# A change to a kernel

A Trainium2 kernel in raw Bass. Each change is traced through the code before it is run; then its result is given, and at the end why.

## The inputs

From the reference program:

~~~python
kernel_name = 'mk_decoder_preln_d2_seqx_r8_617a9c'
~~~

The reference program's inputs, by name, type and shape:

~~~text
x: float32 [8, 256, 128]
ctx_1024: float32 [8, 256, 128]
mask_SxS2_ik0: int32 [256, 256]
L0_attn_A_real: float32 [128]
L0_attn_A_imag: float32 [128]
L0_attn_B: float32 [128, 128]
L0_attn_C: float32 [128, 128]
L0_xattn_Wq: float32 [128, 128]
L0_xattn_bq: float32 [128]
L0_xattn_Wk: float32 [128, 128]
L0_xattn_bk: float32 [128]
L0_xattn_Wv: float32 [128, 128]
L0_xattn_bv: float32 [128]
L0_xattn_Wo: float32 [128, 128]
L0_xattn_bo: float32 [128]
L0_ffn_Wg: float32 [128, 128]
L0_ffn_bg: float32 [128]
L0_ffn_We: float32 [8, 128, 128]
L0_ffn_be: float32 [8, 128]
L1_attn_bv_q: float32 [128]
L1_attn_bv_k: float32 [128]
L1_attn_bv_v: float32 [128]
L1_xattn_Wq: float32 [128, 128]
L1_xattn_bq: float32 [128]
L1_xattn_Wk: float32 [128, 128]
L1_xattn_bk: float32 [128]
L1_xattn_Wv: float32 [128, 128]
L1_xattn_bv: float32 [128]
L1_xattn_Wo: float32 [128, 128]
L1_xattn_bo: float32 [128]
L1_ffn_Wg: float32 [8, 128]
L1_ffn_W1: float32 [8, 256, 128]
L1_ffn_W2: float32 [8, 128, 256]
L1_ffn_W3: float32 [8, 256, 128]
~~~

## The kernel

This version passes the check below. Parts that the changes do not touch are left out, as marked.

~~~python
from contextlib import ExitStack
import concourse.bass as bass
from concourse import mybir
ALU = mybir.AluOpType
ACT = mybir.ActivationFunctionType
AX = mybir.AxisListType
F32 = mybir.dt.float32
BF16 = mybir.dt.bfloat16
I32 = mybir.dt.int32
P = 128
B, S, D = 8, 256, 128
NT = B * S // P
H, HD = 16, 8
E = 8
HID = 256
CAP = B * S // E
# ... lines 17 to 23 left out
SLOT = 16
SLOTS = 2 * B
NTILE = SLOT * SLOTS
LEAD = 24
AT = dict(
# ... lines 29 to 35 left out
    ff_norm=33, ff_apply=35, ff_turn=38, ff_copy=38, ff_logit=41, ff_lcopy=40, ff_max=42, ff_exp=43, ff_hot=43,
    ff_inv=45, ff_hturn=44, ff_hcopy=44, ff_hstore=48, ff_hload=52, ff_mask0=53, ff_mask1=57, ff_mask2=61, ff_mask3=63,
    ff_expert0=64, ff_expert1=64, ff_relu=65, ff_add=64, ff_stats=66,
# ... lines 39 to 45 stand in the diff
            ff_turn=(0, 0), ff_logit=(2, 1), ff_hturn=(2, 0), ff_expert=(0, 1),
            sg_turn=(2, 0), sg_score=(1, None), sg_out=(1, 1), mask=(2, None))
FIRST, END = -60, NTILE + 40
NSSM, NQ, NFF, NSG, NQ1, NMOE = range(6)
NORMS = 6
EARLY = dict(ssm=(0, 8, 4), ctx=(0, 8, 4), k=(0, 5, 4), q=(0, 8, 4))
def due(step, first, count):
    i, left = divmod(step - first, SLOT)
# ... lines 54 to 60 left out
def decoder(nc, a, out):
    ctx = ExitStack()
    with ctx:
        def sb(name, shape, dt=F32):
            return ctx.enter_context(nc.sbuf_tensor(name, shape, dt))
        def sem(name):
            return ctx.enter_context(nc.semaphore(name))
# ... lines 68 to 71 left out
        score_ps = [bank(f"score_ps{i}") for i in range(2)]
        st_ps = [bank(f"st_ps{i}") for i in range(2)]
        pv_ps = bank("pv_ps")
        work_ps = [bank(f"work_ps{i}") for i in range(3)]
        lane_ps, o_ps, t_ps = work_ps[0:2], pv_ps, work_ps[2]
        quad_ps = [o_ps, t_ps]
# ... lines 78 to 91 stand in the diff
        blockf = sb("blockf", [P, P])
        emask = sb("emask", [P, E])
# ... lines 94 to 103 left out
        CQ, CK, CAR, CAI, CSQ, CSK, CV = 0, 2, 4, 5, 6, 7, 8
        sgn = sb("sgn", [P, 4])
        svb = sb("svb", [P, P])
        wg_pad = sb("wg_pad", [P, 248])
# ... lines 108 to 113 left out
        t1, t2 = sb("t1", [P, S]), sb("t2", [P, S])
# ... lines 115 to 117 left out
        z6 = sb("z6", [P, NT, D])
# ... lines 119 to 133 left out
        kraw, qraw = ring("kraw", 2, [P, S]), ring("qraw", 2, [P, S])
# ... lines 135 to 177 left out
        zT6 = oT_all[:, :, :].rearrange("p a (b n) -> p (a b) n", n=P)
        xgT = z_all[:, :, :].rearrange("p a (b n) -> p (a b) n", n=P)
        xg = probs_all[:, 16:24, :].rearrange("p a (b n) -> p (a b) n", n=P)
# ... lines 181 to 200 stand in the diff
        nm8 = sb("nm8", [P, E])
        rs8 = sb("rs8", [P, E])
# ... lines 203 to 205 left out
        def dram(name, shape, dt):
            return nc.dram_tensor(name, shape, dt, kind="Internal").ap()
# ... lines 208 to 214 stand in the diff
        pool_const, pool_step, pool_late = sem("pool_const"), sem("pool_step"), sem("pool_late")
        act_setup, setup_ps, setup_act = sem("act_setup"), sem("setup_ps"), sem("setup_act")
# ... lines 217 to 223 left out
        z_ready = [sem(f"z_ready{i}") for i in range(NORMS)]
# ... lines 225 to 236 left out
        s_psum, s_maxed = sem("s_psum"), sem("s_maxed")
        m_split, mT_psum, m_copied = sem("m_split"), sem("mT_psum"), sem("m_copied")
        m_neg, emx_ready, em_ready = sem("m_neg"), sem("emx_ready"), sem("em_ready")
        st_psum, exp_done = sem("st_psum"), sem("exp_done")
# ... lines 241 to 248 left out
        tanh_done, aw_ready = sem("tanh_done"), sem("aw_ready")
        rows_out = sem("rows_out")
# ... lines 251 to 261 stand in the diff
        up_psum, tanh1_done, hT_ready = sem("up_psum"), sem("tanh1_done"), sem("hT_ready")
        down_psum, y_ready = sem("down_psum"), sem("y_ready")
# ... lines 264 to 272 left out
        SCORE_AT = tuple((pair, qt) for pair in range(8) for qt in range(2))
        def spot(item):
            i, half_ = SPOT[item]
# ... lines 276 to 287 left out
        turn_moe = []
        for src, dst in ((w1n, w1T), (w3n, w3T)):
            turn_moe += [([src[:, i, :] for i in range(4 * j, 4 * j + 4)], dst[:, 4 * j:4 * j + 4, :]) for j in range(4)]
        turn_moe += [([w2n[:, 2 * j + i // 2, P * (i % 2):P * (i % 2) + P] for i in range(4)],
# ... lines 292 to 299 stand in the diff
            return a[n].rearrange("(n o) -> n o", o=1)
        N_SMALL = 13
        @block.sync
        def _(sp):
# ... lines 304 to 315 left out
            sp.dma_start(x_all[:, 2:NT, :], a["x"][1:B].rearrange("b (t p) d -> p (b t) d", p=P)).then_inc(ld_x, 16)
# ... lines 317 to 325 left out
            def store_parts(src_parts, scr, plan, stored):
                slot = 0
                for run in plan:
                    n = len(run)
                    src = src_parts[:, run[0]:run[0] + 1, :].to_broadcast([P, n, S]) if run[0] == run[-1] else \
                        src_parts[:, 0:n, :]
                    sp.dma_start(scr[slot:slot + n].rearrange("s p n -> p s n"), src).then_inc(stored, 16)
# ... lines 333 to 368 left out
            for step in range(FIRST, END):
# ... lines 370 to 390 left out
                if step == AT["moe_load"]:
# ... lines 392 to 394 left out
                    sp.dma_start(w1n[:, :, :], a["L1_ffn_W1"].rearrange("e (t p) c -> p (e t) c", p=P)).then_inc(ld_moe, 16)
                    sp.dma_start(w3n[:, :, :], a["L1_ffn_W3"].rearrange("e (t p) c -> p (e t) c", p=P)).then_inc(ld_moe, 16)
                    sp.dma_start(w2n[:, :, :], a["L1_ffn_W2"].rearrange("e c h -> c e h")).then_inc(ld_moe, 16)
# ... lines 398 to 408 stand in the diff
        def _(pool):
            n = [0]
            def step_(ins):
                n[0] += 1
                ins.then_inc(pool_step, 1)
                pool.wait_ge(pool_step, n[0])
            ts, tt = pool.tensor_scalar, pool.tensor_tensor
            step_(pool.memset(ident[:, :], 0.0))
            step_(pool.affine_select(out=ident[:, :], in_=ident[:, :], compare_op=ALU.not_equal, fill=1.0,
                                     base=0, pattern=[[-1, P]], channel_multiplier=1))
# ... lines 419 to 421 left out
            pool.memset(wg_pad[:, :], 0.0).then_inc(pool_const, 1)
# ... lines 423 to 438 left out
            pool.memset(stk_f[96:128, 0:24 * P], 1.0 + 0x3F80 / float(2 ** 23)).then_inc(pool_const, 1)
            pool.wait_ge(pool_const, 3)
            def constants():
                pool.iota(iota_rev[:, :], pattern=[[-1, P]], base=P, channel_multiplier=0,
                          allow_small_or_imprecise_dtypes=True)
                step_(pool.memset(halfmask[:, :], 0.5))
                for c in (0, 256):
                    ins = pool.affine_select(out=halfmask[:, c:c + P], in_=halfmask[:, c:c + P], compare_op=ALU.is_ge,
                                             fill=0.0, base=0, pattern=[[1, P]], channel_multiplier=-1)
# ... lines 448 to 460 stand in the diff
                                             base=-E * i, pattern=[[-1, E]], channel_multiplier=1))
                step_(pool.tensor_copy(below[:, :].rearrange("p (c e) -> p c e", e=E),
                                       emask[:, :].unsqueeze(1).to_broadcast([P, NT, E])))
                pool.tensor_copy(blockf[:, :], below[:, :])
                step_(pool.tensor_copy(blockb[:, :], below[:, :]))
                pool.affine_select(out=below[:, :].rearrange("p (c e) -> p c e", e=E),
                                   in_=below[:, :].rearrange("p (c e) -> p c e", e=E), compare_op=ALU.is_gt,
                                   fill=0.0, base=0, pattern=[[E, NT], [0, E]], channel_multiplier=-1
# ... lines 469 to 475 left out
            def decayed(b):
                pool.wait_ge(scan_done, b + 1)
                tt(ha[b % 2][:, 0, :], ga[b % 2][:, 0, :], t1[:, :], ALU.mult)
                tt(ha[b % 2][:, 1, :], ga[b % 2][:, 1, :], t2[:, :], ALU.mult).then_inc(h_ready, 1)
            def split(src, parts, done):
# ... lines 481 to 483 left out
                tt(parts[:, 2, :], rest[:, :], parts[:, 1, :], ALU.subtract).then_inc(done, 1)
# ... lines 485 to 492 left out
            def split_max(k):
                pool.wait_ge(s_maxed, SLOT * (k + 1))
# ... lines 495 to 502 left out
                tt(part(2), rest_, part(1), ALU.subtract).then_inc(m_split, 1)
            def masked_part(b):
# ... lines 505 to 507 left out
                tt(em[b % 2][:, :, :, :], mvx[b % 2][:, :, :, :],
                   emx[b % 2][:, :, :].unsqueeze(3).to_broadcast([P, 2, H, 9]), ALU.mult).then_inc(em_ready, 1)
            def add_experts(b):
                pool.wait_ge(relu_done, b + 1)
                tt(xs(b), xs(b), ytmp[b % 2][:, :, :], ALU.add).then_inc(x_ready[NFF], 1)
            def sign_norm(b):
# ... lines 514 to 521 left out
                ins.then_inc(z_ready[NSG], 1)
                pool.wait_ge(z_ready[NSG], b + 1)
# ... lines 524 to 557 left out
            def gather(u):
                pool.indirect_dma_start(out=xg[:, u, :], out_offset=None, in_=zrows[:, :],
                                        in_offset=bass.IndirectOffsetOnAxis(ap=ids[:, u:u + 1], axis=0)
                                        ).then_inc(gathered[u if u < 2 else u // 2 + 1], 16)
            def scatter(u):
                pool.wait_ge(y_ready, u + 1)
                wait(pool, scattered, 32 * (u // 2))
                pool.indirect_dma_start(out=out.rearrange("b s d -> (b s) d"),
                                        out_offset=bass.IndirectOffsetOnAxis(ap=ids[:, u:u + 1], axis=0),
# ... lines 567 to 577 stand in the diff
                scatter(2 * e)
                scatter(2 * e + 1)
# ... lines 580 to 583 left out
        def _(act):
            def copy(o, i):
                return act.activation(o, i, ACT.Copy)
# ... lines 587 to 594 left out
            def turned(i):
                act.wait_ge(setup_ps, i + 1)
                n = len(turn[i][0]) * P
                src, dst = banks[i][:, 0:n].rearrange("p (k n) -> p k n", n=P), turn[i][1]
                if i == 1:
                    src = src.rearrange("p k (h d) -> p k h d", d=HD)
                    dst = dst.rearrange("p k (d h) -> p k h d", d=HD)
                copy(dst, src).then_inc(setup_act, 1)
# ... lines 603 to 607 left out
            act.activation(svs, svrow, ACT.Sign).then_inc(act_setup, 1)
            turned(2)
            def norm_apply(i, b, o):
# ... lines 611 to 614 left out
                ins.then_inc(z_ready[i], 1)
            def z_turned(i, b, o, ps):
                act.wait_ge(zT_psum[i], b + 1)
                copy(o, ps).then_inc(zT_ready[i], 1)
            def context_turned(b):
                act.wait_ge(ctxT_psum, b + 1)
                copy(ctxT[:, b, :], spot("ctx_turn")).then_inc(ctxT_ready, 1)
            def keys(k):
                act.wait_ge(kv_psum, k + 1)
                wait(act, k_split, k - 1)
                act.activation(kraw[k % 2][:, :], spot("kv_mm")[:, 0:S], ACT.Identity,
                               bias=cols[:, CK + k // B:CK + k // B + 1]).then_inc(k_raw, 1)
# ... lines 627 to 629 left out
            def masked_values(b):
                act.wait_ge(mv_psum, b + 1)
                wait(act, em_ready, b - 1)
                copy(mvx[b % 2][:, :, :, :], spot("mv_mm")[:, 0:2 * H * 9]).then_inc(mv_ready, 1)
            def queries(k):
                act.wait_ge(q_psum, k + 1)
                wait(act, q_split, k - 1)
                act.activation(qraw[k % 2][:, :], spot("q_mm"), ACT.Identity,
                               bias=cols[:, CQ + k // B:CQ + k // B + 1]).then_inc(q_raw, 1)
            def maxima_turned(k):
# ... lines 640 to 642 left out
                copy(mT[k % 2][:, :], spot("max_turn")[0:48, :]).then_inc(m_copied, 1)
# ... lines 644 to 646 left out
            def exps(n):
# ... lines 648 to 650 left out
                act.activation(probs[n % 12][:, :, :], st_ps[n % 2][:, :], ACT.Exp, scale=SCALE).then_inc(exp_done, 1)
            def evacuate(n):
                act.wait_ge(pv_done, 2 * n + 2)
                copy(oT_all[:, n % 8, :], pv_ps[:, 0:S]).then_inc(o_evac, 1)
            def attention_turned(k):
# ... lines 656 to 658 left out
                copy(attT[k % 2][:, :], spot("att_turn")).then_inc(attT_ready, 1)
            def logits(b):
                act.wait_ge(lg_psum, b + 1)
                wait(act, hot_ready, b - 1)
                copy(lexp[b % 2][:, :, :], spot("ff_logit")).then_inc(lg_copied, 1)
            def logit_exps(b):
                act.wait_ge(lg_max, b + 1)
                wait(act, lg_exp, b)
                for t in range(2):
                    ins = act.activation(ejunk[:, t, :], lexp[b % 2][:, t, :], ACT.Exp,
                                         bias=lmax[b % 2][:, 2 + t:3 + t], accum_out=lmax[b % 2][:, 4 + t:5 + t])
                ins.then_inc(lg_exp, 1)
            def hot_turned(b):
# ... lines 672 to 675 left out
                copy(hotTb[b % 2][:, :], spot("ff_hturn")[0:E, :]).then_inc(hotT_ready, 1)
# ... lines 677 to 684 left out
            def signs(b):
                act.wait_ge(zT_psum[NSG], b + 1)
                wait(act, sg_psum, b - 1)
                act.activation(kb[b % 2][:, :], spot("sg_turn"), ACT.Sign)
                act.activation(qb[b % 2][:, :], spot("sg_turn"), ACT.Sign, scale=sgn[:, 2:3]).then_inc(zT_ready[NSG], 1)
            def tanhs(b):
                act.wait_ge(sg_psum, b + 1)
# ... lines 692 to 697 stand in the diff
                if 0 <= step < NTILE:
                    exps(step)
# ... lines 700 to 746 left out
                for b in due(step, AT["sg_sign"], B):
                    signs(b)
                for b in due(step, AT["sg_tanh"], B):
# ... lines 750 to 763 stand in the diff
                act.wait_ge(xgT_psum, u + 1)
                copy(xgT[:, u, :], lane_ps[u % 2][:, 0:P]).then_inc(xgT_ready, 1)
            def gated(u):
# ... lines 767 to 769 left out
                act.activation(act1[u % 2], score_ps[u % 2][:, 0:S], ACT.Tanh, scale=0.5).then_inc(tanh1_done, 1)
# ... lines 771 to 778 left out
        def _(pe):
            mm = nc.tensor.matmul
            tr = nc.tensor.transpose
# ... lines 782 to 806 left out
            def z_turn(i, b, z, item):
                pe.wait_ge(z_ready[i], b + 1)
# ... lines 809 to 812 left out
            def drive(b):
                pe.wait_ge(zT_ready[NSSM], b + 1)
                ps = take("ssm_drive", wa_ready, b + 1)
                mm(ps[:, :], wT[:, SB, :], zT_ssm[b % 2], start=True, stop=True).then_inc(w_psum, 1)
# ... lines 817 to 849 left out
            def queries(k):
# ... lines 851 to 853 left out
                mm(ps[:, :], wT[:, WQ + l, :], zT_q[k % 2], start=True, stop=True).then_inc(q_psum, 1)
            def score_tile(n):
# ... lines 856 to 858 left out
                wait(pe, s_maxed, n - 1)
                pair, qt = SCORE_AT[u]
# ... lines 861 to 871 left out
            def st_bias(n):
                wait(pe, exp_done, n - 1)
                mm(st_ps[n % 2][:, :], identb[:, :], mbias[:, n % 2, :].unsqueeze(1).to_broadcast([P, 2, S]),
                   start=True, stop=False)
            def st_tile(n):
# ... lines 877 to 881 left out
                if not masked:
                    wait(pe, exp_done, n - 1)
# ... lines 884 to 888 left out
            def values(n):
                k, q = divmod(n, NQUAD)
                o, i = divmod(q, 2)
                pe.wait_ge(exp_done, 4 * n + 4)
# ... lines 893 to 943 left out
            def hot_turn(b):
                pe.wait_ge(hot_ready, b + 1)
                ps = take("ff_hturn", hotT_ready, b + 1)
                for t in range(2):
                    ins = tr(ps[0:E, P * t:P * t + P], hot[b % 2][:, t, :], ident[:, :])
                ins.then_inc(hotT_psum, 1)
            def experts(b, t):
                ps = take("ff_expert", relu_done, b + 1) if t == 0 else spot("ff_expert")
                y = ps[:, P * t:P * t + P]
                mm(y, hotT[b % 2][:, P * t:P * t + P], b_exp[:, :], start=True, stop=False)
# ... lines 954 to 959 stand in the diff
                mm(ps[:, 0:S], kb[b % 2][:, 0:P], qb[b % 2][:, :], start=True, stop=True)
                mm(ps[:, S:S + P], kb[b % 2][:, P:S], qb[b % 2][:, P:S], start=True, stop=True).then_inc(sg_psum, 1)
            def sign_out(b):
# ... lines 963 to 965 left out
                mm(ps[:, 0:P], w[:, 0:P], v[:, 0, :], start=True, stop=True)
                mm(ps[:, P:2 * P], w[:, P:S], v[:, 0, :], start=True, stop=False)
                mm(ps[:, P:2 * P], w[:, S:384], v[:, 1, :], start=False, stop=True).then_inc(y_psum[NSG], 1)
            for step in range(FIRST, END):
# ... lines 970 to 1018 left out
                    z_turn(NSG, b, z_sg[b % 2], "sg_turn")
                for b in due(step, AT["sg_score"], B):
# ... lines 1021 to 1053 stand in the diff
            pe.wait_ge(pick_ready, 4)
            mm(t_ps[:, 152:153], below[:, :], cum[:, P - 1:P], start=True, stop=True)
            mm(t_ps[:, 160:160 + E], ones[:, :], g[:, 24:24 + E], start=True, stop=True).then_inc(pick_psum, 1)
# ... lines 1057 to 1068 stand in the diff
                    pe.wait_ge(y_ready, u - 1)
                for t in range(2):
                    ins = mm(quad_ps[u % 2][:, 0:P], hT[u % 2][:, t, :], w2T[:, 2 * (u // 2) + t, :],
                             start=(t == 0), stop=(t == 1))
                ins.then_inc(down_psum, 1)
            pe.wait_ge(moe_wT, len(turn_moe))
            def turn_in(u):
# ... lines 1076 to 1081 left out
                tr(lane_ps[u % 2][:, 0:P], xg[:, u, :], ident[:, :]).then_inc(xgT_psum, 1)
# ... lines 1083 to 1102 left out
        def _(dve):
            n = [0]
            def link(ins):
                n[0] += 1
                ins.then_inc(dve_chain, 1)
                dve.wait_ge(dve_chain, n[0])
            ts, tt, stt = dve.tensor_scalar, dve.tensor_tensor, dve.scalar_tensor_tensor
# ... lines 1110 to 1137 left out
            tt(v[M2], v[T1_], v[Z0], ALU.add).then_inc(tab_sq, 1)
# ... lines 1139 to 1169 left out
            def small_weights():
# ... lines 1171 to 1182 left out
                tt(row_parts[:, 2, :, :], row_rest, row_parts[:, 1, :, :], ALU.subtract).then_inc(rows_split, 1)
# ... lines 1184 to 1186 left out
            def mask_bias():
# ... lines 1188 to 1190 left out
                ts(mbias[:, :, :], turned, -1.0, -BIG, ALU.add, ALU.mult).then_inc(mbias_ready, 1)
# ... lines 1192 to 1201 left out
            def residual(i, b, ps):
                dve.wait_ge(y_psum[i], b + 1)
                tt(xs(b), xs(b), ps.rearrange("p (t d) -> p t d", t=2), ALU.add).then_inc(x_ready[i], 1)
# ... lines 1205 to 1207 left out
            def maximum(m):
                k, u = divmod(m, SLOT)
                pair, qt = SCORE_AT[u]
# ... lines 1211 to 1214 left out
                if k < B:
                    dve.tensor_reduce(mx[k % 2][:, qt, 2 * pair:2 * pair + 2], s2, AX.X, ALU.max).then_inc(s_maxed, 1)
                else:
# ... lines 1218 to 1221 left out
                    ins.then_inc(s_maxed, 1)
            def masked_max(b):
                k = B + b
                dve.wait_ge(s_maxed, SLOT * (k + 1))
                wait(dve, em_ready, b - 1)
                ts(emx[b % 2][:, :, :], mx[k % 2][:, :, :], -SCALE, -1.0e-9, ALU.mult, ALU.min).then_inc(m_neg, 1)
            def normalise(k):
# ... lines 1229 to 1239 left out
                tt(a4, t4[:, :, :, 0:HD], r4.unsqueeze(3).to_broadcast([P, 16, 2, HD]), ALU.mult).then_inc(norm_done, 1)
# ... lines 1241 to 1250 left out
            def one_hot(b):
# ... lines 1252 to 1255 left out
                dve.tensor_reduce(hot[b % 2][:, :, :], lhit[:, :, :].rearrange("p t (g e) -> p t e g", e=E),
                                  AX.X, ALU.max).then_inc(hot_ready, 1)
# ... lines 1258 to 1267 left out
            for step in range(FIRST, END):
# ... lines 1269 to 1311 left out
                for b in due(step, AT["sg_add"], B):
                    residual(NSG, b, spot("sg_out"))
# ... lines 1314 to 1357 stand in the diff
            link(dve.tensor_copy(g[:, 5:6], t_ps[:, 148:149]))
            link(ts(cum[:, :], cum[:, :], g[:, 5:6], g[:, 4:5], ALU.add, ALU.is_le))
            link(tt(eq[:, :], eq[:, :], cum[:, :], ALU.mult))
            link(tt(sel[:, :], sel[:, :], eq[:, :], ALU.add))
            dve.wait_ge(gate_exp, 1)
            dve.tensor_tensor_scan(cum[:, :], ones[:, :], sel[:, :], 0.0, ALU.mult, ALU.add)
            link(dve.tensor_tensor_reduce(eq[:, :], ex[:, :], sel[:, :], 1.0, 0.0, ALU.mult, ALU.add, g[:, 22:23]))
            ts(g[:, 24:24 + E], emask[:, :], g[:, 22:23], None, ALU.mult).then_inc(pick_ready, 1)
            dve.wait_ge(pick_psum, 5)
            dve.reciprocal(rs8[:, :], t_ps[:, 160:160 + E])
            link(dve.tensor_copy(g[:, 6:7], t_ps[:, 152:153]))
            link(stt(pos[:, :], cum[:, :], g[:, 6:7], sel[:, :], ALU.add, ALU.mult))
            ts(pos[:, :], pos[:, :], -1.0, None, ALU.add).then_inc(pick_ready, 1)
            dve.wait_ge(pick_psum, 6)
            link(dve.tensor_copy(slot_i[:, :], t_ps[:, 256:384]))
            ts(high_i[:, :], slot_i[:, :], 4, None, ALU.arith_shift_right)
# ... lines 1374 to 1390 stand in the diff
                dve.wait_ge(wslot_ready, u + 1)
                if e >= 2:
# ... lines 1393 to 1395 left out
            for u in range(UNITS):
                dve.wait_ge(ws_psum, u + 1)
                ts(wlog[:, u:u + 1], lane_ps[u % 2][:, S:S + 1], nm8[:, u // 2:u // 2 + 1], None,
                   ALU.add).then_inc(ws_added, 1)
# ... lines 1400 to 1429 left out
~~~

## The check

Each version is built for the chip and then run in the instruction-level simulator with its race detector on. The run must end, and the outputs must be finite and agree with the reference within bounds. A version can fail by a data race, a semaphore race, a deadlock, NaN or inf, wrong values, a read of memory that it has not written, or a refusal by the build. The simulator fills memory that was never written with NaN and refuses most reads of bytes that still belong to an earlier tile. The race detector takes semaphore waits and drains, with what follows from them, as order. Queue order serves between TensorE's matmuls and transposes, except in the row-tile case below; on another engine it does not order a compute instruction's write after an earlier compute instruction's read, whatever the distance. It also counts as data races, when nothing orders them, two engines on one PSUM bank and 32-partition quadrant, reads included; two matmuls from different row tiles of one tiling mode into one bank and quadrant; and two Pool instructions in which different Q7 cores both read or both write the same 16 partitions, the cores being counted from each operand's start partition. A wait on an engine's compute instruction covers its earlier compute instructions. Most reads of SBUF or PSUM bytes last written under another tensor's name are refused, padding included.

## Change 1, to the kernel above

~~~diff
--- before.py
+++ after.py
@@ -39,7 +39,9 @@
     sg_norm=66, sg_turn=74, sg_sign=74, sg_score=76, sg_tanh=77, sg_weight=77, sg_out=83, sg_add=83, sg_stats=85,
     moe_norm=158, moe_apply=165,
     small_read=-52, rows_store=-30, mask_bits=26, mask_turn=32, mask_bias=35,
-    constants=-20, constants_moe=206, moe_load=216,
+    constants=-20, constants_moe=246, moe_load=216,
+    gate_turn0=262, gate_turn1=263, gate_turn2=267, gate_turn3=268,
+    gate_copy0=263, gate_copy1=264, gate_copy2=268, gate_copy3=269,
 )
 SPOT = dict(q_turn=(1, 0), q_mm=(0, 0), max_turn=(0, 0), out_turn=(2, None), att_turn=(0, 0), att_proj=(0, 1),
             ssm_turn=(0, 0), ssm_drive=(1, 0), ssm_read=(1, 1), ctx_turn=(1, 0), kv_mm=(1, None), mv_mm=(0, None),
@@ -78,14 +80,17 @@
         banks = score_ps + st_ps
         def turn_bank(i):
             return (lane_ps + score_ps)[i % 4]
+        GATE = ((range(0, 4), score_ps[0]), (range(4, 8), score_ps[1]), (range(8, 12), st_ps[0]),
+                (range(12, 14), st_ps[1]), (range(14, 16), score_ps[0]))
         ident = sb("ident", [P, P])
         identb = sb("identb", [P, P], BF16)
         ones = sb("ones", [P, P])
         iota_rev = sb("iota_rev", [P, P])
-        iota16 = sb("iota16", [P, 16])
         tokp = sb("tokp", [P, 2])
-        tilec = sb("tilec", [P, NT])
-        digits = sb("digits", [P, 3], I32)
+        tilen = sb("tilen", [P, P])
+        tileb = sb("tileb", [P, P], BF16)
+        signed, room, first = sb("signed", [P, 6]), sb("room", [P, 6]), sb("first", [P, 6])
+        stride, offset = sb("stride", [P, 6, 6]), sb("offset", [P, 6, 6])
         halfmask = sb("halfmask", [P, 384])
         blockb = sb("blockb", [P, P], BF16)
         below = sb("below", [P, P])
@@ -181,20 +186,23 @@
         sc, ex, eq, cum = er[:, 0:P], er[:, P:S], ei[:, 0:P], ei[:, P:S]
         sel, pos = t1[:, 0:P], t1[:, P:S]
         g = sb("g", [P, 64])
-        uthr = sb("uthr", [P, 12], I32)
-        V, DB, F, NF = uthr[:, 0:1], uthr[:, 1:2], uthr[:, 2:5], uthr[:, 5:8]
-        shifted = sb("shifted", [P, 16, 3], I32)
-        cntb = sb("cntb", [P, 4], BF16)
-        cand = [eq, cum, sel]
+        found, tried, base = sb("found", [P, 1]), sb("tried", [P, 6]), sb("base", [P, 6])
+        cntb = sb("cntb", [P, 6], BF16)
+        cand = [eq, cum, sel, pos]
+        upper, lower = kraw[0][:, 0:P], kraw[0][:, P:S]
+        whole, parts_i = kraw[1][:, 0:P], kraw[1][:, P:S].bitcast(I32)
+        key_i, scandj = qraw[0][:, 0:P].bitcast(I32), [qraw[1][:, 0:P], qraw[1][:, P:S]]
         m8 = zT_all[0:1, 7, :]
         probs_b = probs_all[:, :, :].rearrange("p a n -> p (a n)").bitcast(BF16)
-        hot_high = probs_b[:, 0:P * 16].rearrange("p (n k) -> p n k", k=16)
-        hot_low = probs_b[:, P * 16:2 * P * 16].rearrange("p (n k) -> p n k", k=16)
-        place = probs_b[:, 2 * P * 16:4 * P * 16].rearrange("p (v n k) -> p v n k", v=2, k=16)
+        hot_high = probs_b[:, 0:P * 16].rearrange("p (c k e) -> p c k e", c=NT, e=E)
+        hot_low = probs_b[:, P * 16:2 * P * 16].rearrange("p (k n) -> p k n", k=16)
+        place = probs_b[:, 2 * P * 16:4 * P * 16].rearrange("p (v k n) -> p v k n", v=2, k=16)
         slot_i, high_i = ei[:, 0:P].bitcast(I32), t2[:, P:S].bitcast(I32)
-        high_f, low_f = t2[:, 0:P], t1[:, P:S]
-        idpair = sb("idpair", [16, 32 * E])
-        idrows = sb("idrows", [16, E, 16], I32)
+        high_f, low_f = (v_.bitcast(BF16)[:, 0:P] for v_ in (t2[:, 0:P], t1[:, P:S]))
+        idpair = sb("idpair", [P, 2, 16, E], BF16)
+        spread = sb("spread", [P, 2, P], BF16)
+        lowmask = sb("lowmask", [P, 16])
+        idspread, idsum = sb("idspread", [P, 4, 16, E]), sb("idsum", [P, 2, 2, E])
         ids = sb("ids", [P, 2 * E], I32)
         wslot = sb("wslot", [P, 2 * E])
         wlog = sb("wlog", [P, 2 * E])
@@ -208,7 +216,6 @@
         kscr = [dram(f"kscr{i}", (SPLITS, P, S), BF16) for i in range(3)]
         qscr = [dram(f"qscr{i}", (SPLITS, P, S), BF16) for i in range(3)]
         hotscr = [dram(f"hotscr{i}", (E, S), BF16) for i in range(2)]
-        idscr = dram("idscr", (E, CAP), I32)
         zrows = dram("zrows", (B * S, D), F32)
         ld_tab, ld_x0, ld_ssm, ld_qk, ld_vo = sem("ld_tab"), sem("ld_x0"), sem("ld_ssm"), sem("ld_qk"), sem("ld_vo")
         ld_small, ld_x, ld_ff, ld_moe = sem("ld_small"), sem("ld_x"), sem("ld_ff"), sem("ld_moe")
@@ -251,11 +258,11 @@
         zT6_psum, zT6_ready = sem("zT6_psum"), sem("zT6_ready")
         pick_ready, pick_psum = sem("pick_ready"), sem("pick_psum")
         nm_ready, gate_exp = sem("nm_ready"), sem("gate_exp")
-        cnt_ready, tot_psum = sem("cnt_ready"), sem("tot_psum")
+        try_ready, cnt_ready, sign_ready, tot_psum = sem("try_ready"), sem("cnt_ready"), sem("sign_ready"), sem("tot_psum")
         moe_turned, moe_wT = sem("moe_turned"), sem("moe_wT")
         hot_low_ready = sem("hot_low_ready")
-        hot_tiles, id_psum, idrows_ready = sem("hot_tiles"), sem("id_psum"), sem("idrows_ready")
-        ids_stored, ids_ready = sem("ids_stored"), sem("ids_ready")
+        hot_tiles, id_psum, idpair_ready = sem("hot_tiles"), sem("id_psum"), sem("idpair_ready")
+        idspread_psum, ids_ready = sem("idspread_psum"), sem("ids_ready")
         ws_added = sem("ws_added")
         gathered = [sem(f"gathered{i}") for i in range(E + 1)]
         xgT_psum, xgT_ready, ws_psum, wslot_ready = sem("xgT_psum"), sem("xgT_ready"), sem("ws_psum"), sem("wslot_ready")
@@ -292,8 +299,11 @@
                       w2T[:, 4 * j:4 * j + 4, :]) for j in range(4)]
         UNITS = 2 * E
         AHEAD = 7
-        TP = 9
-        DIGITS = [(b, 2) for b in range(29, 0, -2)] + [(0, 1)]
+        TP = 4
+        STRIDES = [7 ** i for i in range(5, -1, -1)]
+        SIGNS = (1.0, 1.0, 1.0, 1.0, -1.0, -1.0)
+        NTRY, NVEC = len(SIGNS), 4
+        NSTEP = 2 * len(STRIDES)
         def row_of(n):
             return a[n].rearrange("(o n) -> o n", o=1)
         def col_of(n):
@@ -398,11 +408,6 @@
             sp.wait_ge(z_ready[NMOE], B)
             sp.dma_start(zrows.rearrange("(t p) d -> p t d", p=P), z6[:, :, :]).then_inc(rows_out, 16)
             sp.dma_start(out.rearrange("b (t p) d -> p (b t) d", p=P), x_all[:, :, :]).then_inc(rows_out, 16)
-            sp.wait_ge(idrows_ready, 1)
-            sp.dma_start(idscr.rearrange("e (h l) -> h e l", l=16), idrows[:, :, :]).then_inc(ids_stored, 16)
-            sp.wait_ge(ids_stored, 16)
-            sp.dma_start(ids[:, :].rearrange("p (e i) -> p e i", i=2), idscr.rearrange("e (p i) -> p e i", i=2)
-                         ).then_inc(ids_ready, 16)
             sp.wait_ge(rows_out, 32)
             sp.wait_ge(scattered, 16 * UNITS)
         @block.gpsimd
@@ -448,13 +453,26 @@
                 ins.then_inc(pool_late, 1)
                 pool.wait_ge(pool_late, 1)
             def constants_moe():
-                pool.iota(iota16[:, :], pattern=[[1, 16]], base=0, channel_multiplier=0,
-                          allow_small_or_imprecise_dtypes=True)
                 pool.iota(tokp[:, :], pattern=[[0, 2]], base=0, channel_multiplier=1,
                           allow_small_or_imprecise_dtypes=True)
-                pool.iota(tilec[:, :], pattern=[[1, NT]], base=0, channel_multiplier=0,
-                          allow_small_or_imprecise_dtypes=True)
-                pool.iota(digits[:, :], pattern=[[1, 3]], base=1, channel_multiplier=0)
+                step_(pool.iota(tilen[:, :].rearrange("p (c e) -> p c e", e=E), pattern=[[1, NT], [0, E]], base=0,
+                                channel_multiplier=0, allow_small_or_imprecise_dtypes=True))
+                pool.tensor_copy(tileb[:, :], tilen[:, :])
+                step_(pool.memset(spread[:, :, :], 1.0))
+                v_ = spread[:, :, :].rearrange("p u (g l) -> p u g l", l=16)
+                step_(pool.affine_select(out=v_, in_=v_, compare_op=ALU.is_ge, fill=0.0, base=0,
+                                         pattern=[[-64, 2], [-8, 8], [0, 16]], channel_multiplier=1))
+                step_(pool.affine_select(out=v_, in_=v_, compare_op=ALU.is_ge, fill=0.0, base=7,
+                                         pattern=[[64, 2], [8, 8], [0, 16]], channel_multiplier=-1))
+                for j, sign_ in enumerate(SIGNS):
+                    pool.memset(room[:, j:j + 1], CAP - 0.5 if sign_ > 0 else 2 * CAP - B * S - 1.0)
+                    pool.memset(signed[:, j:j + 1], sign_)
+                    for i, d in enumerate(STRIDES):
+                        off = (j + 1) * d if sign_ > 0 else 0.5 - (j + 1) * d
+                        pool.memset(offset[:, i, j:j + 1], off)
+                        pool.memset(stride[:, i, j:j + 1], sign_ * d)
+                        if i == 0:
+                            pool.memset(first[:, j:j + 1], off - sign_ * 2.0 ** 15)
                 step_(pool.memset(emask[:, :], 0.0))
                 for i in range(NT):
                     step_(pool.affine_select(out=emask[:, :], in_=emask[:, :], compare_op=ALU.not_equal, fill=1.0,
@@ -567,11 +585,10 @@
                                         in_=ysc[u // 2 % 2][:, u % 2, :], in_offset=None, compute_op=ALU.add,
                                         ).then_inc(scattered, 16)
             pool.wait_ge(hot_low_ready, 1)
-            tt(place[:, 1, 0:E * TP, :].rearrange("p (c e) k -> p c (e k)", e=E),
-               hot_low[:, 0:E * TP, :].rearrange("p (c e) k -> p c (e k)", e=E),
-               tilec[:, 0:TP].unsqueeze(2).to_broadcast([P, TP, E * 16]), ALU.mult).then_inc(hot_tiles, 1)
+            tt(place[:, 1, 0:TP, :], hot_low[:, 0:TP, :], tileb[:, :].unsqueeze(1).to_broadcast([P, TP, P]),
+               ALU.mult).then_inc(hot_tiles, 1)
             pool.wait_ge(rows_out, 32)
-            pool.wait_ge(ids_ready, 16)
+            pool.wait_ge(ids_ready, 1)
             for u in range(AHEAD):
                 gather(u)
             for e in range(E):
@@ -692,6 +709,10 @@
                 wait(act, y_psum[NSG], b - 1)
                 act.activation(aw[b % 2][:, :], spot("sg_score")[:, 0:384], ACT.Tanh,
                                scale=2.0 / float(D) ** 0.5).then_inc(tanh_done, 1)
+            def gate_copy(j):
+                act.wait_ge(zT6_psum, j + 1)
+                tiles, ps = GATE[j]
+                copy(zT6[:, tiles.start:tiles.stop, :], ps[:, 0:P * len(tiles)]).then_inc(zT6_ready, 1)
             for step in range(FIRST, END):
                 if step == 0:
                     act.wait_ge(rows_ld, 48)
@@ -750,14 +771,23 @@
                     tanhs(b)
                 for b in due(step, AT["moe_apply"], B):
                     norm_apply(NMOE, b, z6s(b))
-            for j in range(4):
-                act.wait_ge(zT6_psum, j + 1)
-                copy(zT6[:, 4 * j:4 * j + 4, :], banks[j][:, :]).then_inc(zT6_ready, 1)
+                for j in range(4):
+                    if step == AT[f"gate_copy{j}"]:
+                        gate_copy(j)
+            gate_copy(4)
+            for n in range(NSTEP):
+                key, k = (upper, whole)[n // len(STRIDES)], n % len(STRIDES)
+                f = tried if k > 0 else (first, offset[:, 0, :])[n // len(STRIDES)]
+                act.wait_ge(try_ready, n + 1)
+                with nc.allow_low_precision(reason="a sum of 128 signs is a whole number of at most 8 bits"):
+                    for j in range(NVEC, NTRY):
+                        ins = act.activation(scandj[j - NVEC], key, ACT.Sign, bias=f[:, j:j + 1],
+                                             accum_out=cntb[:, j:j + 1])
+                ins.then_inc(sign_ready, 1)
+                act.wait_ge(moe_turned, n + 1)
+                copy(turn_moe[n][1], turn_bank(n)[:, :].rearrange("p (k n) -> p k n", n=P)).then_inc(moe_wT, 1)
             act.wait_ge(nm_ready, 1)
             act.activation(ex[:, :], sc[:, :], ACT.Exp, bias=g[:, 2:3]).then_inc(gate_exp, 1)
-            for i in range(len(turn_moe)):
-                act.wait_ge(moe_turned, i + 1)
-                copy(turn_moe[i][1], turn_bank(i)[:, :].rearrange("p (k n) -> p k n", n=P)).then_inc(moe_wT, 1)
             act.wait_ge(hot_low_ready, 1)
             act.activation(place[:, 0, :, :], hot_low, ACT.Copy, scale=tokp[:, 0:1]).then_inc(hot_tiles, 1)
             def turned_in(u):
@@ -954,6 +984,24 @@
                 for e in range(E):
                     ins = mm(y, zm[:, e, P * t:P * t + P], w_exp[:, e, :], start=False, stop=(e == E - 1))
                 ins.then_inc(y_psum[NFF], 1)
+            def gate_turn(j):
+                tiles, ps = GATE[j]
+                pe.wait_ge(z_ready[NMOE], tiles.stop // 2)
+                if j == 0:
+                    pe.wait_ge(s_maxed, NTILE)
+                if j == 2:
+                    pe.wait_ge(exp_done, NTILE)
+                if j == 4:
+                    pe.wait_ge(zT6_ready, 1)
+                for k, c in enumerate(tiles):
+                    ins = tr(ps[:, P * k:P * k + P], z6[:, c, :], ident[:, :])
+                ins.then_inc(zT6_psum, 1)
+            def gate_scores(j):
+                pe.wait_ge(zT6_ready, j + 1)
+                for c in GATE[j][0]:
+                    ins = mm(o_ps[:, 0:P], wg_pad[:, 120 - E * c:248 - E * c], zT6[:, c, :], start=(c == 0),
+                             stop=(c == NT - 1))
+                return ins
             def sign_scores(b):
                 pe.wait_ge(zT_ready[NSG], b + 1)
                 ps = take("sg_score", tanh_done, b + 1)
@@ -1021,33 +1069,31 @@
                     sign_scores(b)
                 for b in due(step, AT["sg_out"], B):
                     sign_out(b)
-            pe.wait_ge(z_ready[NMOE], B)
+                for j in range(4):
+                    if step == AT[f"gate_turn{j}"]:
+                        gate_turn(j)
+            for j in range(4):
+                gate_scores(j)
+            gate_turn(4)
+            gate_scores(4).then_inc(pick_psum, 1)
+            pe.wait_ge(ld_moe, 48)
             pe.wait_ge(pool_late, 2)
-            for j in range(4):
-                for k in range(4):
-                    ins = tr(banks[j][:, P * k:P * k + P], z6[:, 4 * j + k, :], ident[:, :])
-                ins.then_inc(zT6_psum, 1)
-            for c in range(NT):
-                if c % 4 == 0:
-                    pe.wait_ge(zT6_ready, c // 4 + 1)
-                ins = mm(o_ps[:, 0:P], wg_pad[:, 120 - E * c:248 - E * c], zT6[:, c, :], start=(c == 0), stop=(c == NT - 1))
-            ins.then_inc(pick_psum, 1)
-            pe.wait_ge(pick_ready, 1)
-            tr(t_ps[0:1, 0:P], g[:, 0:1], ident[:, :]).then_inc(pick_psum, 1)
-            pe.wait_ge(pick_ready, 2)
-            mm(t_ps[:, 128:129], m8[0:1, P:2 * P], ones[0:1, 0:1], start=True, stop=True)
-            mm(t_ps[:, 136:136 + E], ones[0:1, :], m8[0:1, P:P + E], start=True, stop=True).then_inc(pick_psum, 1)
-            pe.wait_ge(ld_moe, 48)
-            for step_ in range(1 + len(DIGITS)):
-                n = 1 if step_ == 0 else 2 ** DIGITS[step_ - 1][1] - 1
-                pe.wait_ge(cnt_ready, step_ + 1)
-                mm(o_ps[:, 256:256 + n], blockb[:, :], cntb[:, 0:n], start=True, stop=True).then_inc(tot_psum, 1)
-                if step_ < len(turn_moe):
-                    if step_ >= 4:
-                        pe.wait_ge(moe_wT, step_ - 3)
-                    for k, src in enumerate(turn_moe[step_][0]):
-                        ins = tr(turn_bank(step_)[:, P * k:P * k + P], src, ident[:, :])
-                    ins.then_inc(moe_turned, 1)
+            for n in range(NSTEP):
+                if n >= 4:
+                    pe.wait_ge(moe_wT, n - 3)
+                for k, src in enumerate(turn_moe[n][0]):
+                    ins = tr(turn_bank(n)[:, P * k:P * k + P], src, ident[:, :])
+                ins.then_inc(moe_turned, 1)
+                pe.wait_ge(cnt_ready, n + 1)
+                pe.wait_ge(sign_ready, n + 1)
+                mm(o_ps[:, 256:256 + NTRY], blockb[:, :], cntb[:, :], start=True, stop=True).then_inc(tot_psum, 1)
+                if n == 0:
+                    pe.wait_ge(pick_ready, 1)
+                    tr(t_ps[0:1, 0:P], g[:, 0:1], ident[:, :]).then_inc(pick_psum, 1)
+                if n == 2:
+                    pe.wait_ge(pick_ready, 2)
+                    mm(t_ps[:, 128:129], m8[0:1, P:2 * P], ones[0:1, 0:1], start=True, stop=True)
+                    mm(t_ps[:, 136:136 + E], ones[0:1, :], m8[0:1, P:P + E], start=True, stop=True).then_inc(pick_psum, 1)
             pe.wait_ge(pick_ready, 3)
             mm(t_ps[:, 144:145], blockf[:, :], g[:, 20:21], start=True, stop=True)
             mm(t_ps[:, 148:149], below[:, :], cum[:, P - 1:P], start=True, stop=True).then_inc(pick_psum, 1)
@@ -1057,12 +1103,14 @@
             pe.wait_ge(pick_ready, 5)
             tr(t_ps[:, 256:384], pos[:, :], ident[:, :]).then_inc(pick_psum, 1)
             pe.wait_ge(hot_tiles, 3)
-            for e in range(E):
-                for c in range(NT):
-                    n = E * c + e
-                    ins = mm(st_ps[0][0:16, 32 * e:32 * e + 32].rearrange("p (v k) -> p v k", v=2), hot_high[:, n, :],
-                             place[:, :, n, :], start=(c == 0), stop=(c == NT - 1))
+            for c in range(NT):
+                ins = mm(st_ps[0][:, 0:S].rearrange("p (v k e) -> p v k e", v=2, e=E), hot_high[:, c, :, :].rearrange("p k e -> p (k e)"),
+                         place[:, :, :, E * c:E * c + E], start=(c == 0), stop=(c == NT - 1))
             ins.then_inc(id_psum, 1)
+            pe.wait_ge(idpair_ready, 1)
+            for u in range(2):
+                ins = mm(st_ps[1][:, S * u:S * u + S], spread[:, u, :], idpair[:, :, :, :], start=True, stop=True)
+            ins.then_inc(idspread_psum, 1)
             def down(u):
                 pe.wait_ge(hT_ready, u + 1)
                 if u >= 2:
@@ -1314,44 +1362,53 @@
                 for b in due(step, AT["sg_stats"], B):
                     stats_after(NSG, b)
             dve.wait_ge(pool_late, 2)
-            for k, (b, _) in enumerate(DIGITS):
-                ts(shifted[:, k, :], digits[:, :], b, None, ALU.logical_shift_left)
+            dve.tensor_reduce(lowmask[:, :], ident[:, :].rearrange("p (j l) -> p l j", l=16), AX.X, ALU.max)
             dve.wait_ge(pick_psum, 1)
             link(dve.tensor_copy(sc[:, :], o_ps[:, 0:P]))
-            dve.tensor_reduce(g[:, 0:1], sc[:, :], AX.X, ALU.max).then_inc(pick_ready, 1)
-            dve.wait_ge(pick_psum, 2)
-            link(dve.tensor_reduce(m8[0:1, 0:E], t_ps[0:1, 0:P].rearrange("p (c e) -> p e c", e=E), AX.X, ALU.max))
-            ts(m8[0:1, P:2 * P].rearrange("p (c e) -> p c e", e=E), m8[0:1, 0:E].unsqueeze(1).to_broadcast([1, NT, E]),
-               -1.0, None, ALU.mult).then_inc(pick_ready, 1)
-            dve.wait_ge(pick_psum, 3)
-            dve.tensor_copy(nm8[:, :], t_ps[:, 136:136 + E])
-            dve.tensor_copy(g[:, 2:3], t_ps[:, 128:129]).then_inc(nm_ready, 1)
-            room = float(CAP) - 0.5
-            ts(eq[:, :], sc[:, :], 0.0, None, ALU.is_ge, ALU.add, accum_out=cntb[:, 0:1]).then_inc(cnt_ready, 1)
-            dve.wait_ge(tot_psum, 1)
-            link(ts(V, o_ps[:, 256:257], room, -1.0, ALU.is_lt, ALU.mult))
-            width = 2 ** DIGITS[0][1] - 1
-            link(tt(F[:, 0:width], shifted[:, 0, 0:width], V.to_broadcast([P, width]), ALU.bitwise_xor))
-            for k, (b, bits) in enumerate(DIGITS):
-                width = 2 ** bits - 1
-                for j in range(width):
-                    ins = ts(cand[j], sc[:, :], F[:, j:j + 1].bitcast(F32), None, ALU.is_ge, ALU.add,
-                             accum_out=cntb[:, j:j + 1])
+            link(ts(key_i, sc[:, :].bitcast(I32), 31, 1, ALU.arith_shift_right, ALU.logical_shift_right))
+            link(tt(key_i, key_i, sc[:, :].bitcast(I32), ALU.bitwise_xor))
+            link(ts(parts_i, key_i, 16, None, ALU.arith_shift_right))
+            dve.tensor_copy(upper, parts_i).then_inc(try_ready, 1)
+            dve.memset(found[:, :], -2.0 ** 15)
+            def meanwhile(m):
+                if m == 0:
+                    dve.tensor_reduce(g[:, 0:1], sc[:, :], AX.X, ALU.max).then_inc(pick_ready, 1)
+                if m == 1:
+                    dve.wait_ge(pick_psum, 2)
+                    link(dve.tensor_reduce(m8[0:1, 0:E], t_ps[0:1, 0:P].rearrange("p (c e) -> p e c", e=E), AX.X, ALU.max))
+                if m == 2:
+                    ts(m8[0:1, P:2 * P].rearrange("p (c e) -> p c e", e=E),
+                       m8[0:1, 0:E].unsqueeze(1).to_broadcast([1, NT, E]), -1.0, None, ALU.mult).then_inc(pick_ready, 1)
+                if m == 3:
+                    link(ts(key_i, key_i, 65535, None, ALU.bitwise_and))
+                if m == 4:
+                    dve.tensor_copy(lower, key_i)
+                if m == 7:
+                    dve.wait_ge(pick_psum, 3)
+                    dve.tensor_copy(nm8[:, :], t_ps[:, 136:136 + E])
+                    dve.tensor_copy(g[:, 2:3], t_ps[:, 128:129]).then_inc(nm_ready, 1)
+            for m in range(NSTEP):
+                half_, k = divmod(m, len(STRIDES))
+                key = (upper, whole)[half_]
+                f = tried if k > 0 else (first, offset[:, 0, :])[half_]
+                dve.wait_ge(try_ready, m + 1)
+                for j in range(NVEC):
+                    ins = ts(cand[j], key, f[:, j:j + 1], None, ALU.is_ge, ALU.add, accum_out=cntb[:, j:j + 1])
                 ins.then_inc(cnt_ready, 1)
-                if k + 1 < len(DIGITS):
-                    after = 2 ** DIGITS[k + 1][1] - 1
-                    tt(NF[:, 0:after], shifted[:, k + 1, 0:after], V.to_broadcast([P, after]), ALU.bitwise_xor)
-                dve.wait_ge(tot_psum, k + 2)
-                link(ts(g[:, 44:44 + width], o_ps[:, 256:256 + width], room, None, ALU.is_ge, ALU.add, accum_out=g[:, 47:48]))
-                link(ts(DB, g[:, 47:48], float(2 ** b), None, ALU.mult))
-                if k + 1 < len(DIGITS):
-                    tt(V, V, DB, ALU.bitwise_xor)
-                    link(tt(F[:, 0:after], NF[:, 0:after], DB.to_broadcast([P, after]), ALU.bitwise_xor))
-                else:
-                    link(tt(V, V, DB, ALU.bitwise_xor))
-            thr = V.bitcast(F32)
-            ts(sel[:, :], sc[:, :], thr, None, ALU.is_gt, ALU.add, accum_out=g[:, 20:21])
-            link(ts(eq[:, :], sc[:, :], thr, None, ALU.is_equal))
+                if k + 1 < len(STRIDES):
+                    stt(base[:, :], signed[:, :], found[:, 0:1], offset[:, k + 1, :], ALU.mult, ALU.add)
+                meanwhile(m)
+                dve.wait_ge(tot_psum, m + 1)
+                link(stt(g[:, 40:46], o_ps[:, 256:256 + NTRY], 1.0, room[:, :], ALU.mult, ALU.is_ge, accum_out=g[:, 47:48]))
+                if k + 1 < len(STRIDES):
+                    stt(tried[:, :], stride[:, k, :], g[:, 47:48], base[:, :], ALU.mult, ALU.add).then_inc(try_ready, 1)
+                link(stt(found[:, :], g[:, 47:48], float(STRIDES[k]), found[:, :], ALU.mult, ALU.add))
+                if m == len(STRIDES) - 1:
+                    link(ts(whole, upper, found[:, 0:1], 65536.0, ALU.subtract, ALU.mult))
+                    dve.memset(found[:, :], 0.0)
+                    tt(whole, whole, lower, ALU.add).then_inc(try_ready, 1)
+            ts(sel[:, :], whole, found[:, 0:1], None, ALU.is_gt, ALU.add, accum_out=g[:, 20:21])
+            link(ts(eq[:, :], whole, found[:, 0:1], None, ALU.is_equal))
             dve.tensor_tensor_scan(cum[:, :], ones[:, :], eq[:, :], 0.0, ALU.mult, ALU.add).then_inc(pick_ready, 1)
             dve.wait_ge(pick_psum, 4)
             ts(g[:, 4:5], t_ps[:, 144:145], -1.0, float(CAP), ALU.mult, ALU.add)
@@ -1374,17 +1431,25 @@
             link(ts(slot_i[:, :], slot_i[:, :], 15, None, ALU.bitwise_and))
             dve.tensor_copy(high_f, high_i[:, :])
             link(dve.tensor_copy(low_f, slot_i[:, :]))
-            every = iota16[:, :].unsqueeze(1).to_broadcast([P, P, 16])
-            tt(hot_low, low_f.unsqueeze(2).to_broadcast([P, P, 16]), every, ALU.is_equal).then_inc(hot_low_ready, 1)
-            tt(hot_high, high_f.unsqueeze(2).to_broadcast([P, P, 16]), every, ALU.is_equal)
+            for k in range(16):
+                ins = ts(hot_low[:, k, :], low_f, float(k), None, ALU.is_equal)
+            ins.then_inc(hot_low_ready, 1)
+            for k in range(16):
+                ts(hot_high[:, :, k, :], high_f.rearrange("p (c e) -> p c e", e=E), float(k), None, ALU.is_equal)
             dve.wait_ge(hot_low_ready, 1)
-            tt(place[:, 1, E * TP:P, :].rearrange("p (c e) k -> p c (e k)", e=E),
-               hot_low[:, E * TP:P, :].rearrange("p (c e) k -> p c (e k)", e=E),
-               tilec[:, TP:NT].unsqueeze(2).to_broadcast([P, NT - TP, E * 16]), ALU.mult).then_inc(hot_tiles, 1)
+            tt(place[:, 1, TP:16, :], hot_low[:, TP:16, :], tileb[:, :].unsqueeze(1).to_broadcast([P, 16 - TP, P]),
+               ALU.mult).then_inc(hot_tiles, 1)
             dve.wait_ge(id_psum, 1)
-            link(dve.tensor_copy(idpair[:, :], st_ps[0][0:16, 0:32 * E]))
-            pair = idpair[:, :].rearrange("p (e v k) -> p e v k", v=2, k=16)
-            stt(idrows[:, :, :], pair[:, :, 1, :], float(P), pair[:, :, 0, :], ALU.mult, ALU.add).then_inc(idrows_ready, 1)
+            tt(idpair[:, :, :, :].rearrange("p v k e -> p (v k) e"),
+               st_ps[0][:, 0:S].rearrange("p (n e) -> p n e", e=E),
+               emask[:, :].unsqueeze(1).to_broadcast([P, 32, E]), ALU.mult).then_inc(idpair_ready, 1)
+            dve.wait_ge(idspread_psum, 1)
+            link(tt(idspread[:, :, :, :], st_ps[1][:, :].rearrange("p (n l e) -> p n l e", n=4, e=E),
+                    lowmask[:, :].unsqueeze(1).unsqueeze(3).to_broadcast([P, 4, 16, E]), ALU.mult))
+            link(dve.tensor_reduce(idsum[:, :, :, :].rearrange("p u v e -> p (u v) e"),
+                                   idspread[:, :, :, :].rearrange("p n l e -> p n e l"), AX.X, ALU.add))
+            stt(ids[:, :].rearrange("p (e u) -> p u e", u=2), idsum[:, :, 1, :], float(P), idsum[:, :, 0, :],
+                ALU.mult, ALU.add).then_inc(ids_ready, 1)
             def weigh(u):
                 e = u // 2
                 dve.wait_ge(down_psum, u + 1)
~~~

### Trace

1. Hunks in order.
   - AT: `constants_moe` moves from 206 to 246; gate_turn and gate_copy steps are added.
   - Buffers: `GATE` banks; new `tilen`, `tileb`, `signed`, `room`, `first`, `stride`, `offset`; `iota16`, `tilec`, `digits` are removed.
   - Search state: `found`, `tried`, `base`, a six-wide `cntb`, keys in `kraw`/`qraw`, relaid `hot_high`, `hot_low`, `place`, `idpair`, new `spread`, `idspread`, `idsum`.
   - `idscr`, its two DMAs and `ids_stored` are removed. Semaphores `try_ready`, `sign_ready`, `idpair_ready`, `idspread_psum` are added.
   - Constants: `NTRY` 6, `NVEC` 4, `NSTEP` 12, base-7 strides.
   - Pool: new constants; the place product covers 4 of 16 low digits; `ids_ready` is 1.
   - ACT: gate copies, two Sign counts per step, weight copies interleaved.
   - PE: gate turns in the loop, counts and weight turns, ids by matmul.
   - DVE: key, search loop, one-hots, ids.

2. Gate banks. B=8, NTILE=256. `gate_turn(0)` waits `s_maxed` 256, which is SLOT·2B, so the readers of score_ps are finished. `gate_turn(2)` waits `exp_done` 256 before taking st_ps. `gate_turn(4)` reuses score_ps[0] after `zT6_ready` 1, the copy of group 0. moe_apply for b is due at 165+16b. Group 3 needs `z_ready[NMOE]` 7, from b=6 at step 261, and is placed at 268. The last batch, at 277, is used after the loop. No cycle appears.

3. Are there as many weight turns as steps? `turn_moe` holds 4+4+4=12 and NSTEP is 12. At n=4 PE waits `moe_wT` 1, which frees turn_bank(0). ACT at step n waits `try_ready` n+1, counts, then waits `moe_turned` n+1, which PE issues before its count wait. At n=2 the turn bank is score_ps[0]; `gate_scores(4)` had waited `zT6_ready` 5, so its copy is finished.

4. Search values. Digits 0 to 6 with strides 16807 down to 1 cover 117649, above 65536. For j<4 a count of at least 255.5 means 256. For Sign, the sum is 2·count−2048 and room is 512−2048−1, the same test. The bias 0.5−(j+1)d minus found never gives zero on integer keys. `first` subtracts sign·2^15, matching found=−32768. In the second half found is 0 and `offset[:, 0, :]` serves. `whole` is exact where upper equals found; other keys fall outside the tried range on the right side. Sign sums reach 128 in magnitude and are even, hence exact in bf16.

5. Counts of `try_ready`: 1 from the copy to `upper`, 2 to 6 from m=0..4, 7 from `tt(whole, ...)` at m=5, 8 to 12 from m=6..10. Readers wait m+1, at most 12. Does ACT overwrite `cntb[:, 4:6]` while PE reads it? ACT's next wait follows DVE's `tot_psum` wait, which PE's matmul raises. Closed by `dve.wait_ge(tot_psum, m + 1)`.
   `tried` is rewritten only after that same wait, and PE had waited `sign_ready`, so ACT's bias reads are finished.

6. `o_ps` columns 256..261: DVE reads through a linked stt before the next `cnt_ready`, so PE's next matmul comes after it. `t_ps`: PE writes at n=2 after `pick_ready` 2, raised after DVE's linked read at m=1. No bank overlap.

7. `found`, first trip. The writing lines are
   `dve.tensor_copy(upper, parts_i).then_inc(try_ready, 1)` followed by `dve.memset(found[:, :], -2.0 ** 15)`.
   The memset carries no increment and follows the one that does. At m=0 the queue runs `dve.wait_ge(try_ready, 1)`, four ts counts, the last raising `cnt_ready`, then `stt(base[:, :], signed[:, :], found[:, 0:1], ...)`. Is the memset waited for anywhere before that read? `try_ready` 1 covers instructions up to the copy, not the memset after it. DVE never waits on `cnt_ready`. `meanwhile(0)` and the wait on `tot_psum` come after the stt. The last link is on `parts_i`, before the memset. No wait or drain covers it.

8. Could the four counts between suffice? The Trainium skill on the Vector engine says its pipeline flush does not make a same-engine read-after-write safe, naming a [P,1] scalar operand, yet measured that one intervening op removes the staleness. So the chip would probably read −32768. The check, however, takes waits and drains as order, and its queue-order exception is for TensorE. Its remark on distance names only write-after-read, which leaves some doubt. By the stated order this pair is unordered, on every schedule.

9. `found` on later trips. At m=1 `base` reads it after `link(stt(found...))`. At m=5 the memset to 0.0 stands before `tt(whole, ...)`, whose increment is waited for as `try_ready` 7. These close; only the first memset is on the wrong side. `base` at m=0 is read by the `tried` stt after a link, so that pair is ordered.

10. m8, keys and lower. `key_i & 65535` is linked at m=3, copied at m=4, and read at m=5 after a link. The m8 reduce is linked at m=1 and read at m=2. Both close.

11. Ids. The slot is 16·high+low. `spread[q, u, (g l)]` is 1 for 8(8u+g) ≤ q ≤ 8(8u+g)+7, the row (high, e). `lowmask` picks l = p mod 16, giving slot p+128u in column 2e+u. `idpair` values are at most 127, exact in bf16. `hot_high` is covered by the later increment of `hot_tiles`, counted to 3. `spread` and `tileb` are written before `pool_late` 2. The gather waits `ids_ready` 1, and the output is finished by `rows_out`. The moving operand has 2·16·8=256 columns, and st_ps[1] gets 2·256=512 fp32, one bank.

12. Space: new buffers add about 4.3 KB per partition and about 1.9 KB go; the total cannot be formed. The Sign accumulation into bf16 stands inside `nc.allow_low_precision`.

13. Values, counts and banks close. The one open access is the first `found` memset against the `base` stt at m=0, a read-after-write with no covering wait. The forecast is a data race on `found`, with the doubt that the detector may accept four instructions of distance.

Verdict before the run: it fails with a data race (chance of passing: 36 in 100).

### Result

The version failed with a data race.

~~~text
RaceCondition: Single-core race (core 0)
READ(found) without proper synchronization with prior op WRITE(found) which is DVE instruction #1152, but this READ is only synchronized with DVE instructions through #1151.
Prior Instruction I-8600 : DVE Memset out=[dt.float32@found_set:[[1, 128], [1, 1]]] mode=Const constant=3338665984 
Current Instruction I-8606 : DVE TensorScalarPtr out=[dt.float32@base_set:[[6, 128], [1, 6]]] in=[dt.float32@signed_set:[[6, 128], [1, 6]], dt.float32@found_set:[[1, 128], [1, 1]], dt.float32@offset_set+6:[[36, 128], [1, 6]]] op0=AluOpType.mult reverse0=False op1=AluOpType.add reverse1=False apply_transpose=False is_tensor_scalar_addr=False is_scalar_tensor_tensor=True is_tensor_tensor_scan=False negate_second_output=False 
~~~

## Trying a fix

Step 7 found it. I-8600, DVE instruction #1152, is the memset of `found` to -32768; I-8606 is the first `base` stt. `try_ready` 1 covers only through #1151, the copy to `upper`, so the memset must precede that increment.

~~~diff
--- before.py
+++ after.py
@@ -1369,6 +1369,6 @@
             link(tt(key_i, key_i, sc[:, :].bitcast(I32), ALU.bitwise_xor))
             link(ts(parts_i, key_i, 16, None, ALU.arith_shift_right))
+            dve.memset(found[:, :], -2.0 ** 15)
             dve.tensor_copy(upper, parts_i).then_inc(try_ready, 1)
-            dve.memset(found[:, :], -2.0 ** 15)
             def meanwhile(m):
                 if m == 0:
~~~

The copy's increment now also covers the memset, and `dve.wait_ge(try_ready, 1)` precedes the `base` stt, so `found` is ordered without a new count or buffer. The m=5 memset already has this order. The risk is a second fault that the early stop hid: the id matmuls, the one-hot layouts, a left-out user of a reused buffer, or the values of the Sign counts. The recount finds none, so passing is likelier than not. Chance of passing: 75 in 100.

The patched version passed the check.

The pass confirms that the memset now stands before the increment that its first reader waits for; the patched version was not run on a chip. This cures the fault: the order is real, and no wait or semaphore is added. The part of the change that builds the search is kept whole. The code shows no other place to mend, since the m=5 memset already precedes its increment.

## Why change 1 failed

The rule that decides the case is the stated check: waits and drains make order, a wait on an engine's compute instruction covers its earlier compute instructions, and among compute instructions queue order serves only between TensorE's matmuls and transposes, except in the row-tile case. Before the change there was no `found`; the search state `V` got its first value through `link(ts(V, ...))`, whose wait on `dve_chain` stood before every reader.

On a chip, harm is unlikely. The Trainium skill's VectorE page says the pipeline flush does not make a same-engine read-after-write safe, but measured that one intervening DVE op removes the stale read, and here four stand between. That is a measurement and no guarantee; this kernel was not run on a chip.

The trace in hindsight. The forecast before the run was right, and step 7 decided it. Step 8 left open whether four instructions of distance would satisfy the detector; the result settles that they do not. Step 9's claim that "only the first memset is on the wrong side" agrees with the patched version, which moves that line alone and passes. The recounts hold: `try_ready` reaches 7 at m=5 and 12 at m=10, `turn_moe` has 12 entries for 12 steps, and 7 to the sixth is 117649. The pass also settles the space total that step 12 could not form. One clause of step 4 is false and does no harm: keys with `upper` one above `found` give `whole` from 65536 to 131071, which is not outside the tried range, since the first trip of the second half alone tries values up to 6·16807 = 100842. Fewer than 256 keys of an expert have an `upper` above `found`, so every candidate above 65535 is still refused.

To carry over. When an initialising write is added to a queue of an engine other than TensorE, check that a wait or a drain before its first reader covers it, even when reader and writer share the engine and other instructions lie between. A wait on a compute instruction's increment covers the instruction that carries it and the engine's compute instructions before it; a write placed after that instruction needs a wait on its own increment or on that of a later compute instruction of the engine, or an explicit drain, or it can be moved ahead of it.
